# Limiting how many indirect row DMAs the Pool queue has outstanding in the expert dispatch and return

A Trainium2 kernel in raw Bass, reviewed for correctness before it was run.

## The reference

~~~python
import numpy as np
import jax
import jax.numpy as jnp
def _softmax(x, axis=-1):
    return jax.nn.softmax(x, axis=axis)
def _gelu(x):
    return jax.nn.gelu(x, approximate=True)
def _silu(x):
    return jax.nn.silu(x)
def _sigmoid(x):
    return jax.nn.sigmoid(x)
def _layernorm(x, axis=-1, eps=1e-05):
    m = jnp.mean(x, axis=axis, keepdims=True)
    v = jnp.var(x, axis=axis, keepdims=True)
    return (x - m) / jnp.sqrt(v + eps)
def _scatter_add(tgt, idx, src, axis=0):
    return tgt.at[idx].add(src)
def _segment_sum(src, seg, n):
    return jax.ops.segment_sum(src, seg, n)
kernel_name = 'mk_conv_attn_hybrid_d2_conv_nchw512_r4_80571e'
def setup_inputs(seed: int=0):
    np.random.seed(seed)
    _w = jnp.asarray
    def _rec_inputs():
        import jax
        import jax.numpy as jnp
        _gk = jax.random.key(seed)
        x = -0.0002928 + 1 * jax.random.normal(jax.random.fold_in(_gk, 1), (8, 128, 32, 32), jnp.float32)
        return x
    x = _rec_inputs()
    def _L0_conv_setup():
        import jax, jax.numpy as jnp
        import numpy as np
        NUM_HEADS = 8
        HEAD_DIM = 16
        SCALE = HEAD_DIM ** (-0.5)
        key = jax.random.key(seed)
        k_x, k_wp, k_bp, k_wo, k_bo = jax.random.split(key, 5)
        C = 128
        inner = NUM_HEADS * HEAD_DIM
        return {'x': jax.random.normal(k_x, (8, C, 32, 32), dtype=jnp.float32), 'w_proj': jax.random.normal(k_wp, (C, 3 * inner), dtype=jnp.float32) * C ** (-0.5), 'b_proj': jax.random.normal(k_bp, (3 * inner,), dtype=jnp.float32) * 0.02, 'w_out': jax.random.normal(k_wo, (inner, C), dtype=jnp.float32) * inner ** (-0.5), 'b_out': jax.random.normal(k_bo, (C,), dtype=jnp.float32) * 0.02}
    _L0_conv_all = _L0_conv_setup()
    _L0_conv_in = {k: v for k, v in _L0_conv_all.items() if k in ('w_proj', 'b_proj', 'w_out', 'b_out')}
    del _L0_conv_all
    def _L1_attn_setup():
        import jax, jax.numpy as jnp
        import numpy as np
        Q_THRESH = 0.25
        K_THRESH = 0.25
        V_THRESH = 0.3
        MASK_THRESH = 0.1
        NEG_INF = -1000000000.0
        def _spike(u, threshold):
            return (u >= threshold).astype(u.dtype)
        key = jax.random.key(seed)
        k1, k2, k3, k4 = jax.random.split(key, 4)
        B, L, D = (4, 1024, 128)
        x_seq = jax.random.normal(k1, (B, L, D), dtype=jnp.float32)
        Wq = jax.random.normal(k2, (D, D), dtype=jnp.float32) / np.sqrt(D)
        Wk = jax.random.normal(k3, (D, D), dtype=jnp.float32) / np.sqrt(D)
        Wv = jax.random.normal(k4, (D, D), dtype=jnp.float32) / np.sqrt(D)
        return {'x_seq': x_seq, 'Wq': Wq, 'Wk': Wk, 'Wv': Wv}
    _L1_attn_all = _L1_attn_setup()
    _L1_attn_in = {k: v for k, v in _L1_attn_all.items() if k in ('Wq', 'Wk', 'Wv')}
    del _L1_attn_all
    def _L1_ffn_setup():
        import jax, jax.numpy as jnp
        import numpy as np
        E, D, H = (8, 128, 512)
        B, N = (8, 128)
        key = jax.random.key(seed)
        ks = jax.random.split(key, 4)
        def init(k, shape, fan_in):
            return jax.random.normal(k, shape, jnp.float32) * (1.0 / np.sqrt(fan_in))
        return {'x': jax.random.normal(ks[0], (B, N, D), jnp.float32), 'Wr': init(ks[1], (D, E), D), 'br': jnp.zeros((E,), jnp.float32), 'W1': init(ks[2], (E, D, H), D), 'b1': jnp.zeros((E, H), jnp.float32), 'W2': init(ks[3], (E, H, D), H), 'b2': jnp.zeros((E, D), jnp.float32)}
    _L1_ffn_all = _L1_ffn_setup()
    _L1_ffn_in = {k: v for k, v in _L1_ffn_all.items() if k in ('Wr', 'br', 'W1', 'b1', 'W2', 'b2')}
    del _L1_ffn_all
    return {'x': x, 'L0_conv_w_proj': _L0_conv_in['w_proj'], 'L0_conv_b_proj': _L0_conv_in['b_proj'], 'L0_conv_w_out': _L0_conv_in['w_out'], 'L0_conv_b_out': _L0_conv_in['b_out'], 'L1_attn_Wq': _L1_attn_in['Wq'], 'L1_attn_Wk': _L1_attn_in['Wk'], 'L1_attn_Wv': _L1_attn_in['Wv'], 'L1_ffn_Wr': _L1_ffn_in['Wr'], 'L1_ffn_br': _L1_ffn_in['br'], 'L1_ffn_W1': _L1_ffn_in['W1'], 'L1_ffn_b1': _L1_ffn_in['b1'], 'L1_ffn_W2': _L1_ffn_in['W2'], 'L1_ffn_b2': _L1_ffn_in['b2']}
def reference(x, L0_conv_w_proj, L0_conv_b_proj, L0_conv_w_out, L0_conv_b_out, L1_attn_Wq, L1_attn_Wk, L1_attn_Wv, L1_ffn_Wr, L1_ffn_br, L1_ffn_W1, L1_ffn_b1, L1_ffn_W2, L1_ffn_b2):
    import jax
    import jax.numpy as jnp
    def _L0_conv_ref(x, w_proj, b_proj, w_out, b_out):
        import jax, jax.numpy as jnp
        import numpy as np
        NUM_HEADS = 8
        HEAD_DIM = 16
        SCALE = HEAD_DIM ** (-0.5)
        B, C, H, W = x.shape
        N = H * W
        tokens = x.reshape(B, C, N).transpose(0, 2, 1)
        qkv = (tokens @ w_proj + b_proj).reshape(B, N, NUM_HEADS, 3 * HEAD_DIM)
        q, k, v = jnp.split(qkv, 3, axis=-1)
        attn = jnp.einsum('bihd,bjhd->bijh', q, k) * SCALE
        attn = jax.nn.softmax(attn, axis=2)
        res = jnp.einsum('bijh,bjhd->bihd', attn, v).reshape(B, N, NUM_HEADS * HEAD_DIM)
        out = res @ w_out + b_out + tokens
        return out.transpose(0, 2, 1).reshape(B, C, H, W)
    def _L1_attn_ref(x_seq, Wq, Wk, Wv):
        import jax, jax.numpy as jnp
        import numpy as np
        Q_THRESH = 0.25
        K_THRESH = 0.25
        V_THRESH = 0.3
        MASK_THRESH = 0.1
        NEG_INF = -1000000000.0
        def _spike(u, threshold):
            return (u >= threshold).astype(u.dtype)
        B, L, D = x_seq.shape
        u_q = jnp.einsum('bld,ed->ble', x_seq, Wq)
        u_k = jnp.einsum('bld,ed->ble', x_seq, Wk)
        u_v = jnp.einsum('bld,ed->ble', x_seq, Wv)
        s_q = _spike(u_q, Q_THRESH)
        s_k = _spike(u_k, K_THRESH)
        s_v = _spike(u_v, V_THRESH)
        score = jnp.einsum('bld,bmd->blm', s_q, s_k)
        causal = jnp.triu(jnp.ones((L, L), dtype=bool), k=1)
        score = jnp.where(causal, NEG_INF, score)
        router_mask = (score > MASK_THRESH).astype(x_seq.dtype)
        out_spike = jnp.einsum('blm,bmd->bld', router_mask, s_v)
        return out_spike
    def _L1_ffn_ref(x, Wr, br, W1, b1, W2, b2):
        import jax, jax.numpy as jnp
        import numpy as np
        E, D, H = (8, 128, 512)
        B, N = (8, 128)
        b, n, d = x.shape
        xt = x.reshape(-1, d)
        route_prob = jax.nn.softmax(xt.astype(jnp.float32) @ Wr + br, axis=-1)
        routes = jnp.argmax(route_prob, axis=-1)
        p_max = jnp.max(route_prob, axis=-1)
        def expert_step(acc, inp):
            w1, bb1, w2, bb2, e = inp
            h = jax.nn.gelu(xt @ w1 + bb1, approximate=False)
            y = h @ w2 + bb2
            return (acc + y * (routes == e)[:, None].astype(y.dtype), None)
        out, _ = jax.lax.scan(expert_step, jnp.zeros_like(xt), (W1, b1, W2, b2, jnp.arange(E)))
        out = out * (p_max / jax.lax.stop_gradient(p_max))[:, None]
        return out.reshape(b, n, d)
    def _gn(v, G=32, eps=1e-05):
        B_, C_, H_, W_ = v.shape
        g = v.reshape(B_, G, C_ // G, H_, W_)
        m = jnp.mean(g, axis=(2, 3, 4), keepdims=True)
        s = jnp.var(g, axis=(2, 3, 4), keepdims=True)
        return ((g - m) / jnp.sqrt(s + eps)).reshape(v.shape)
    def _ln_c(v, eps=1e-06):
        m = jnp.mean(v, axis=1, keepdims=True)
        s = jnp.var(v, axis=1, keepdims=True)
        return (v - m) / jnp.sqrt(s + eps)
    def _ln_t(v, eps=1e-05):
        m = jnp.mean(v, axis=-1, keepdims=True)
        s = jnp.var(v, axis=-1, keepdims=True)
        return (v - m) / jnp.sqrt(s + eps)
    def _to_tokens(v):
        B_, C_, H_, W_ = v.shape
        return v.reshape(B_, C_, H_ * W_).transpose(0, 2, 1)
    def _from_tokens(t, like):
        B_, C_, H_, W_ = like.shape
        return t.transpose(0, 2, 1).reshape(B_, C_, H_, W_)
    x = _L0_conv_ref(x, L0_conv_w_proj, L0_conv_b_proj, L0_conv_w_out, L0_conv_b_out)
    t = _to_tokens(x)
    t = t + _L1_attn_ref(_ln_t(t), L1_attn_Wq, L1_attn_Wk, L1_attn_Wv)
    t = t + _L1_ffn_ref(_ln_t(t), L1_ffn_Wr, L1_ffn_br, L1_ffn_W1, L1_ffn_b1, L1_ffn_W2, L1_ffn_b2)
    x = _from_tokens(t, x)
    return x
_drawn_inputs = setup_inputs
def setup_inputs(seed=0):
    import zlib
    import numpy as np
    out = dict(_drawn_inputs(seed))
    spreads = {'L1_ffn_br': (0.0, 0.8), 'L1_ffn_b1': (0.0, 2.0), 'L1_ffn_b2': (0.0, 2.0)}
    factors = {'L1_ffn_Wr': 8.0, 'L1_ffn_W1': 8.0, 'L1_ffn_W2': 8.0}
    for name, (base, spread) in spreads.items():
        noise = np.random.default_rng([zlib.crc32(name.encode()), seed]).standard_normal(out[name].shape)
        drawn = base * np.exp(spread * noise) if base else spread * noise
        out[name] = jnp.asarray(drawn.astype(out[name].dtype))
    for name, factor in factors.items():
        out[name] = (out[name] * factor).astype(out[name].dtype)
    return out
~~~

## The kernel before

This version passed the check below.

Parts that the change does not touch are left out, as marked.

~~~python
import concourse.bass as bass
from concourse import mybir
from contextlib import ExitStack
F32 = mybir.dt.float32
BF16 = mybir.dt.bfloat16
I32 = mybir.dt.int32
U32 = mybir.dt.uint32
ALU = mybir.AluOpType
ACT = mybir.ActivationFunctionType
AX = mybir.AxisListType
B, C, N = 8, 128, 1024
HEADS, DH = 8, 16
G = 2
HG = HEADS // G
GROWS = HG * DH
P = 128
KT = N // P
HALF = N // 2
TILES = B * KT
QK_SCALE = DH ** -0.5
Q_THRESH, K_THRESH, V_THRESH, MASK_THRESH = 0.25, 0.25, 0.3, 0.1
LN_EPS = 1e-5
E, HID = 8, 512
HC = HID // P
PORTIONS = (6, 2)
assert sum(PORTIONS) == B
SLOTS = sum(n * KT + E - 1 for n in PORTIONS)
SECOND = PORTIONS[0] * KT + E - 1
def portion(h):
    tiles = PORTIONS[h] * KT
    return PORTIONS[h], tiles, sum(PORTIONS[:h]) * KT, tiles + E - 1, h * SECOND
PARTS = 3
RUNS = [(0, 0, 3), (0, 1, 2), (0, 2, 1)]
KROWS = DH * sum(n for _, _, n in RUNS)
MROWS = 2
MAX_RUNS = [(0, 1, 2), (0, 2, 1)]
MAX_ROWS = DH * sum(n for _, _, n in MAX_RUNS)
STACK_DMAS = 2 * len(RUNS)
TWIN_DMAS = 4 * len(MAX_RUNS)
STEPS = B * G
ITEMS = KT * 2 * HG
S_BANKS, M_SLOTS = 3, 2
S_KINDS = ("score", "proj", "back", "mturn")
M_KINDS = ("max", "v", "oturn", "out")
PV_LAG = 7
COPY_AT = (35, 3)
EARLY, LANE = 7, 41
PROBS = 4
# ... lines 49 to 98 left out
ORDER = job_order()
S_USE = {job: n for n, job in enumerate(j for j in ORDER if j[0] in S_KINDS)}
M_USE = {job: n for n, job in enumerate(j for j in ORDER if j[0] in M_KINDS)}
def score_place(i):
    return i // (KT * HG), i // HG % KT, i % HG
def attention_kernel(nc, sb, psum, sem, x, w_proj, b_proj, w_out, b_out, t_all, mv, ident, identb, parts_dram):
# ... lines 105 to 156 left out
    W_DMAS = 2 + 2 * G
    N_MADE = 2 + G
    N_CONST = 2 + G + 2
    N_PERM = 3
    PARTS_DMAS = 2 * G
# ... lines 162 to 511 left out
def variances(dve, mv, std, h, s_var):
    _, HT, T0, _, _ = portion(h)
    dve.tensor_scalar(std[:, :], mv[:, T0:T0 + HT, 1], LN_EPS, None, ALU.add).then_inc(s_var, 1)
def roots(act, std, s_var, s_std):
    act.wait_ge(s_var, 1)
# ... lines 517 to 520 left out
def normalise(eng, out, t_all, mv, rstd, h, n):
    _, _, T0, _, _ = portion(h)
    return eng.tensor_scalar(out, tile_of(t_all, n + T0), mv[:, bass.ds(n + T0, 1), 0],
                             rstd[:, bass.ds(n, 1)], ALU.subtract, ALU.mult)
BANKS = 8
MASKS = [(m, lo, min(lo + HALF, N)) for m in range(KT) for lo in range(m * P, N, HALF)]
TURN_SPIKE = [("turn", (j,)) for j in range(2)] + [("spike", (s, half)) for s in range(2) for half in range(2)]
SPIKE_V = [("spike_v", (j,)) for j in range(2)]
COUNT = [("count", (j,)) for j in range(4)]
MASK = [("mask", m) for m in MASKS]
SPIKE_FIRST = TURN_SPIKE + SPIKE_V
SPIKE_BODY = MASK + TURN_SPIKE + COUNT + SPIKE_V
SPIKE_LAST = MASK + COUNT
# ... lines 534 to 539 left out
def spike_kernel(nc, sb, psum, sem, h, w_t, wq, wk, wv, t_all, mv, stats, mv_batch, mv_b, ident, sync_too, gpsimd_too):
    HB, HT, T0, _, _ = portion(h)
    std = sb("std", [P, HT], F32)
    rstd = sb("rstd", [P, HT], F32)
# ... lines 544 to 563 left out
    with nc.Block() as block:
# ... lines 565 to 664 left out
        def _(dve):
            def statistics(b, counted):
# ... lines 667 to 669 left out
                for k in range(KT):
                    last = dve.bn_stats(stats[:, k, :], tile_of(t_all, b * KT + (T0 + k)))
                last.then_inc(s_stat, 1)
                dve.wait_ge(s_stat, b * 3 + 1)
# ... lines 674 to 677 left out
                dve.wait_ge(s_stat, b * 3 + 2)
                dve.tensor_copy(mv_b[:, bass.ds(b * KT + T0, KT), :], mv_batch[:, :, :]).then_inc(s_stat, 1)
            def use(b, n, kind, args):
                i, _ = spike_use(b, n)
# ... lines 682 to 700 left out
                elif kind == "count":
                    tiles = t_all[:, bass.ds(b * KT + (T0 + args[0] * 2), 2), :]
                    dve.tensor_tensor(tiles, tiles, ps[:, 0:2 * C].rearrange("p (q c) -> p q c", c=C),
                                      ALU.add).then_inc(s_empty[i], 1)
# ... lines 705 to 722 left out
def routing_kernel(nc, sb, psum, sem, h, wr, br, t_all, z_all, mv, ident, pos, pos_out, slot_expert, slot_start, gain,
                   gpsimd_too):
    HB, HT, T0, HS, S0 = portion(h)
    std = sb("std_r", [P, HT], F32)
    rstd = sb("rstd_r", [P, HT], F32)
# ... lines 728 to 769 left out
    with nc.Block() as block:
# ... lines 771 to 790 left out
        def _(pe):
            pe.wait_ge(s_w, 32)
            for n in range(2 * HB + 1):
                if n < 2 * HB:
# ... lines 795 to 797 left out
                    for q in range(4):
                        mm = pe.transpose(ps_t[n % 2][:, q * P:(q + 1) * P], z_all[:, T0 + 4 * n + q, :], ident[:, :])
                    mm.then_inc(s_turn, 1)
                if n:
# ... lines 802 to 823 left out
        def _(dve):
# ... lines 825 to 834 left out
            with dve.Fori(0, HB) as b:
                for k in range(KT):
                    normalise(dve, tile_of(z_all, b * KT + (T0 + k)), t_all, mv, rstd, h, b * KT + k).then_inc(s_z, 1)
            dve.wait_ge(s_w, 32)
            dve.wait_ge(s_c, 8)
# ... lines 840 to 849 left out
            step(dve.reciprocal(col[4][:, :], col[3][:, :]))
            step(dve.tensor_tensor(gain[:, T0:T0 + HT], col[3][:, :], col[4][:, :], ALU.mult))
            step(dve.tensor_tensor(prob[:, :, :], work[:, :, :], over_e(col[3][:, :]), ALU.is_ge))
            step(dve.tensor_tensor(work[:, :, :], prob[:, :, :], rank[:, :].unsqueeze(1).broadcast_to([P, HT, E]),
                                   ALU.mult))
            step(dve.tensor_reduce(col[5][:, :], work[:, :, :], AX.X, ALU.max))
            dve.tensor_tensor(chosen[:, :, :], work[:, :, :], over_e(col[5][:, :]), ALU.is_ge).then_inc(s_chosen, 1)
            dve.wait_ge(s_sum, 2)
            step(dve.tensor_copy(count[:, :, :], ps_count[:, :].rearrange("p (t e) -> p e t", e=E)))
            step(dve.tensor_tensor_scan(upto[:, :, :].rearrange("p e t -> p (e t)"),
                                        keep[:, :, :].rearrange("p e t -> p (e t)"),
                                        count[:, :, :].rearrange("p e t -> p (e t)"), 0.0, ALU.mult, ALU.add))
            step(dve.tensor_scalar(total_i[:, :], upto[:, :, HT - 1], float(P - 1), None, ALU.add))
            step(dve.tensor_scalar(tiles_i[:, :], total_i[:, :], 7, None, ALU.arith_shift_right))
            step(dve.tensor_copy(tiles_e[:, :], tiles_i[:, :]))
            step(dve.tensor_tensor_scan(end_e[:, :], ones_e[:, :], tiles_e[:, :], 0.0, ALU.mult, ALU.add))
            step(dve.tensor_tensor(total[:, :], end_e[:, :], tiles_e[:, :], ALU.subtract))
            step(dve.tensor_scalar(base_e[:, :], total[:, :], float(P), float(S0 * P), ALU.mult, ALU.add))
            step(dve.tensor_tensor(upto[:, :, :], upto[:, :, :], count[:, :, :], ALU.subtract))
            step(dve.tensor_tensor(count[:, :, :], upto[:, :, :], base_e[:, :].unsqueeze(2).broadcast_to([P, E, HT]),
                                   ALU.add))
            step(dve.tensor_tensor(upto[:, :, :], count[:, :, :], ps_before[:, :].rearrange("p (t e) -> p e t", e=E),
                                   ALU.add))
            step(dve.tensor_tensor(work[:, :, :], upto[:, :, :].rearrange("p e t -> p t e"), chosen[:, :, :], ALU.mult))
            step(dve.tensor_reduce(col[0][:, :], work[:, :, :], AX.X, ALU.add))
            dve.tensor_copy(pos[:, T0:T0 + HT], col[0][:, :])
            step(dve.tensor_scalar(pos_out[:, T0:T0 + HT], col[0][:, :], float(-S0 * P), None, ALU.add))
            step(dve.tensor_tensor(past[:, :, :], slot_no[:, :].unsqueeze(2).broadcast_to([P, HS, E]),
                                   end_e[:, :].unsqueeze(1).broadcast_to([P, HS, E]), ALU.is_ge))
            step(dve.tensor_reduce(slot_f[:, :], past[:, :, :], AX.X, ALU.add))
            dve.tensor_scalar(slot_expert[:, S0:S0 + HS], slot_f[:, :], float(E - 1), None, ALU.min)
            step(dve.tensor_scalar(slot_start[:, S0:S0 + HS], slot_f[:, :], float(E - 1), float(HID), ALU.min, ALU.mult))
def expert_kernel(nc, sb, psum, sem, weights, s_ew, s_sent, s_early, ident, slot_expert, slot_start, rows_in, rows_out,
                  gpsimd_too):
    w1_sb, b1_sb, w2_sb, b2_sb = weights
    w2_flat = w2_sb[:, :, :, :].rearrange("p e k c -> p (e k c)")
    RING = 4
    x_in = sb("x_in", [P, RING, C], F32)
    xt = sb("xt", [P, 2, P], F32)
    w1_of = sb("w1_of", [P, 2, HID], F32)
    b1_of = sb("b1_of", [P, 2, HC], F32)
    hid_t = sb("hid_t", [P, 2, HID], F32)
    y = sb("y", [P, RING, C], F32)
    ps_x = [psum(f"ps_x{i}", [P, HALF], F32) for i in range(2)]
    ps_h = [psum(f"ps_h{i}", [P, HALF], F32) for i in range(2)]
    ps_y = [psum(f"ps_y{i}", [P, HALF], F32) for i in range(2)]
    s_x = [sem(f"e_x{i}") for i in range(RING)]
    s_turn = sem("e_turn")
    s_xt = sem("e_xt")
    s_up = sem("e_up")
    s_w1 = sem("e_w1")
    s_gelu = sem("e_gelu")
    s_down = sem("e_down")
    s_y = sem("e_y")
    s_st = [sem(f"e_st{i}") for i in range(RING)]
    AHEAD = 6
    assert (SLOTS - AHEAD) % RING == 0
    ROUNDS = (SLOTS - AHEAD) // RING
    TURNOVER = (SECOND + 3 - AHEAD) // RING
    assert (SECOND + 3 - AHEAD) % RING == 0
    FETCH = (SECOND - 3 - AHEAD) // RING
    def rounds(i, n):
        return i + n // RING
    with nc.Block() as block:
        @block.sync
        def _(sp):
            def row(s):
                return s * P if isinstance(s, int) else sp.snap(s * P)
            def load(s, r, turned=None):
                first = row(s)
                if turned is not None:
                    sp.wait_ge(s_turn, turned)
                sp.dma_start(x_in[:, r, :], rows_in[bass.ds(first, P), :]).then_inc(s_x[r], 16)
            def store(s, r, h):
                first = row(s - portion(h)[4])
                sp.wait_ge(s_y, s + 1)
                sp.dma_start(rows_out[h][bass.ds(first, P), :], y[:, r, :]).then_inc(s_st[r], 16)
            sp.wait_ge(s_sent[0], 16 * portion(0)[1])
            for s in range(RING):
                load(s, s)
            for s in range(1, AHEAD):
                load(s + 3, (s + 3) % RING, s)
                if s >= 3:
                    store(s - 3, (s - 3) % RING, 0)
            def round_of(i, h):
                for j in range(RING):
                    n = AHEAD + j
                    load(i * RING + (n + 3), (n + 3) % RING, i * RING + n)
                    store(i * RING + (n - 3), (n - 3) % RING, h)
            with sp.Fori(0, FETCH) as i:
                round_of(i, 0)
            sp.wait_ge(s_sent[1], 16 * portion(1)[1])
            with sp.Fori(FETCH, TURNOVER) as i:
                round_of(i, 0)
            for r in range(RING):
                sp.wait_ge(s_st[r], 16 * len(range(r, SECOND, RING)))
            sp.sem_inc(s_early, 1)
            with sp.Fori(TURNOVER, ROUNDS - 1) as i:
                round_of(i, 1)
            for s in range(SLOTS - RING, SLOTS):
                if s + 3 <= SLOTS:
                    load(s + 3, (s + 3) % RING, s)
                store(s - 3, (s - 3) % RING, 1)
            for s in range(SLOTS - 3, SLOTS):
                store(s, s % RING, 1)
            for r in range(RING):
                sp.wait_ge(s_st[r], 16 * len(range(r, SLOTS, RING)))
        @block.gpsimd
        def _(pool):
            gpsimd_too(pool)
        @block.tensor
        def _(pe):
            def turn(s, n, i):
                pe.wait_ge(s_x[n % RING], rounds(i, n) * 16 + 16)
                if n >= 2:
                    pe.wait_ge(s_xt, s - 1)
                pe.transpose(ps_x[n % 2][:, 0:P], x_in[:, n % RING, :], ident[:, :]).then_inc(s_turn, 1)
            def start_of(s):
                return pe.value_load(slot_start[0:1, bass.ds(s, 1)], min_val=0, max_val=(E - 1) * HID)
            def up(s, n):
                pe.wait_ge(s_w1, s + 1)
                pe.wait_ge(s_xt, s + 1)
                if n >= 2:
                    pe.wait_ge(s_gelu, s - 1)
                for k in range(HC):
                    mm = pe.matmul(ps_h[n % 2][:, k * P:(k + 1) * P], w1_of[:, n % 2, k * P:(k + 1) * P],
                                   xt[:, n % 2, :], start=True, stop=True)
                mm.then_inc(s_up, 1)
            def down(s, n, start):
                pe.wait_ge(s_gelu, s + 1)
                if n >= 2:
                    pe.wait_ge(s_y, s - 1)
                for k in range(HC):
                    mm = pe.matmul(ps_y[n % 2][:, 0:C], hid_t[:, n % 2, k * P:(k + 1) * P],
                                   w2_flat[:, bass.ds(start + k * C, C)], start=(k == 0), stop=(k == HC - 1))
                mm.then_inc(s_down, 1)
            pe.wait_ge(s_ew, 64)
            turn(0, 0, 0)
            up(0, 0)
            turn(1, 1, 0)
            regs = [pe.alloc_register(f"start{k}") for k in range(AHEAD + 2)]
            def bodies(s, n, i, count):
                pe.load(regs[0:count], slot_start[0:1, bass.ds(s - 1, count)])
                start = [pe.snap(regs[j], min_val=0, max_val=(E - 1) * HID) for j in range(count)]
                for j in range(count):
                    up(s + j, n + j)
                    turn(s + (j + 1), n + (j + 1), i)
                    down(s + (j - 1), n + (j - 1), start[j])
            bodies(1, 1, 0, AHEAD - 1)
            with pe.Fori(0, ROUNDS) as i:
                bodies(i * RING + AHEAD, AHEAD, i, RING)
            s = SLOTS - 1
            down(s, s, start_of(s))
        @block.scalar
        def _(act):
            def gelu(s, n):
                act.wait_ge(s_up, s + 1)
                if n >= 2:
                    act.wait_ge(s_down, s - 1)
                for k in range(HC):
                    last = act.activation(hid_t[:, n % 2, k * P:(k + 1) * P], ps_h[n % 2][:, k * P:(k + 1) * P], ACT.Gelu,
                                          bias=b1_of[:, n % 2, k:k + 1])
                last.then_inc(s_gelu, 1)
            for s in range(AHEAD):
                gelu(s, s)
            with act.Fori(0, ROUNDS) as i:
                for j in range(RING):
                    gelu(i * RING + (AHEAD + j), AHEAD + j)
        @block.vector
        def _(dve):
            regs = [dve.alloc_register(f"expert{k}") for k in range(AHEAD + 2)]
            def experts(s, n, count):
                back = min(n, 2)
                dve.load(regs[0:back + count], slot_expert[0:1, bass.ds(s - back, back + count)])
                return {j - back: dve.snap(regs[j], min_val=0, max_val=E - 1) for j in range(back + count)}
            def weights_of(s, n, e):
                if n >= 2:
                    dve.wait_ge(s_up, s - 1)
                    dve.wait_ge(s_gelu, s - 1)
                dve.tensor_copy(b1_of[:, n % 2, :], tile_of(b1_sb, e))
                dve.tensor_copy(w1_of[:, n % 2, :], tile_of(w1_sb, e)).then_inc(s_w1, 1)
            def copy_xt(s, n):
                dve.wait_ge(s_turn, s + 1)
                dve.tensor_copy(xt[:, n % 2, :], ps_x[n % 2][:, 0:P]).then_inc(s_xt, 1)
            def result(s, n, i, e):
                dve.wait_ge(s_down, s + 1)
                if n >= RING:
                    dve.wait_ge(s_st[n % RING], rounds(i, n) * 16)
                dve.tensor_tensor(y[:, n % RING, :], ps_y[n % 2][:, 0:C], tile_of(b2_sb, e), ALU.add).then_inc(s_y, 1)
            dve.wait_ge(s_ew, 64)
            def bodies(s, n, i, count):
                of = experts(s, n, count)
                for j in range(count):
                    weights_of(s + j, n + j, of[j])
                    copy_xt(s + j, n + j)
                    if n + j >= 2:
                        result(s + (j - 2), n + (j - 2), i, of[j - 2])
            bodies(0, 0, 0, 1)
            bodies(1, 1, 0, AHEAD - 1)
            with dve.Fori(0, ROUNDS) as i:
                bodies(i * RING + AHEAD, AHEAD, i, RING)
            s = SLOTS - 1
            of = experts(s, s, 1)
            result(s - 1, s - 1, 0, of[-1])
            result(s, s, 0, of[0])
def scatter(pool, h, t, z_all, pos, rows_in, s_sent):
    pool.indirect_dma_start(rows_in, bass.IndirectOffsetOnAxis(ap=pos[:, t:t + 1], axis=0),
                            z_all[:, t, :], None).then_inc(s_sent[h], 16)
def gather(pool, h, z_all, pos_out, rows_out, s_sent, s_back):
    _, HT, T0, _, _ = portion(h)
    pool.wait_ge(s_sent[h], 16 * HT)
    for t in range(T0, T0 + HT):
        pool.indirect_dma_start(z_all[:, t, :], None, rows_out[h],
                                bass.IndirectOffsetOnAxis(ap=pos_out[:, t:t + 1], axis=0)).then_inc(s_back[t // KT], 16)
def result_kernel(nc, sb, psum, sem, z_all, t_all, gain, ident, out, s_back, gpsimd_too):
    RING = 4
    out_t = sb("out_t", [P, RING, HALF], F32)
    ps = [psum(f"ps_out{i}", [P, HALF], F32) for i in range(RING)]
    s_add = sem("o_add")
    s_ot = sem("o_turn")
    s_oc = sem("o_copy")
    s_out = [sem(f"o_out{i}") for i in range(RING)]
    with nc.Block() as block:
        @block.gpsimd
        def _(pool):
            gpsimd_too(pool)
        @block.vector
        def _(dve):
            for t in range(TILES):
                dve.wait_ge(s_back[t // KT], 16 * KT)
                dve.scalar_tensor_tensor(out=t_all[:, t, :], in0=z_all[:, t, :], scalar=gain[:, t:t + 1],
                                         in1=t_all[:, t, :], op0=ALU.mult, op1=ALU.add).then_inc(s_add, 1)
        @block.tensor
        def _(pe):
            for n in range(2 * B):
                pe.wait_ge(s_add, 4 * (n + 1))
                if n >= RING:
                    pe.wait_ge(s_oc, n - RING + 1)
                for q in range(4):
                    mm = pe.transpose(ps[n % RING][:, q * P:(q + 1) * P], t_all[:, 4 * n + q, :], ident[:, :])
                mm.then_inc(s_ot, 1)
        @block.scalar
        def _(act):
            for n in range(2 * B):
                act.wait_ge(s_ot, n + 1)
                if n >= RING:
                    act.wait_ge(s_out[n % RING], 16 * (n // RING))
                act.activation(out_t[:, n % RING, :], ps[n % RING][:, :], ACT.Copy).then_inc(s_oc, 1)
        @block.sync
        def _(sp):
            for n in range(2 * B):
                sp.wait_ge(s_oc, n + 1)
                sp.dma_start(out[n // 2, :, n % 2 * HALF:(n % 2 + 1) * HALF],
                             out_t[:, n % RING, :]).then_inc(s_out[n % RING], 16)
            for r in range(RING):
                sp.wait_ge(s_out[r], 16 * len(range(r, 2 * B, RING)))
def build(nc, x, w_proj, b_proj, w_out, b_out, wq, wk, wv, wr, br, w1, b1, w2, b2, out):
    rows_in = nc.dram_tensor("rows_in", [(SLOTS + 1) * P, C], F32).ap()
    rows_out = [nc.dram_tensor(f"rows_out{h}", [portion(h)[3] * P, C], F32).ap() for h in range(2)]
    parts_dram = nc.dram_tensor("parts_dram", [2, 2, G, 3, GROWS, N], BF16).ap()
    def allocators(ctx, tag=""):
        return (lambda n, s, d: ctx.enter_context(nc.sbuf_tensor(n + tag, s, d)),
                lambda n, s, d: ctx.enter_context(nc.psum_tensor(n + tag, s, d)),
                lambda n: ctx.enter_context(nc.semaphore(n + tag)))
    with ExitStack() as top:
        sb, _, sem = allocators(top)
        t_all = sb("t_all", [P, TILES, C], F32)
        ident = sb("ident", [P, P], F32)
        identb = sb("identb", [P, P], BF16)
        stats = sb("stats", [P, KT, 6], F32)
        mv_batch = sb("mv_batch", [P, KT, 2], F32)
        mv_a = sb("mv_a", [P, TILES, 2], F32)
        mv_b = sb("mv_b", [P, TILES, 2], F32)
        with ExitStack() as ctx:
            attention_kernel(nc, *allocators(ctx), x, w_proj, b_proj, w_out, b_out, t_all, mv_a, ident, identb,
                             parts_dram)
        zeros = sb("zeros", [P, C], F32)
        w_t = sb("w_t", [P, 3, C], F32)
        z_all = sb("z_all", [P, TILES, C], F32)
        pos = sb("pos", [P, TILES], U32)
        pos_out = sb("pos_out", [P, TILES], U32)
        gain = sb("gain", [P, TILES], F32)
        slot_expert = sb("slot_expert", [P, SLOTS], I32)
        slot_start = sb("slot_start", [P, SLOTS], I32)
        w1_sb = sb("w1_sb", [P, E, HID], F32)
        w2_sb = sb("w2_sb", [P, E, HC, C], F32)
        b1_sb = sb("b1_sb", [P, E, HC], F32)
        b2_sb = sb("b2_sb", [P, E, C], F32)
        s_ew = sem("e_w")
        s_clear = sem("e_clear")
        s_zero = sem("e_zero")
        s_early = sem("e_early")
        s_sent = [sem(f"e_sent{h}") for h in range(2)]
        s_back = [sem(f"e_back{b}") for b in range(B)]
        def clear_and_load(sp):
            sp.wait_ge(s_clear, 1)
            sp.dma_start(rows_in.rearrange("(s p) c -> p s c", p=P),
                         zeros[:, :].unsqueeze(1).broadcast_to([P, SLOTS + 1, C])).then_inc(s_zero, 16)
            sp.dma_start(w1_sb[:, :, :], w1.rearrange("e c h -> c e h")).then_inc(s_ew, 16)
            sp.dma_start(w2_sb[:, :, :, :], w2.rearrange("e (k p) c -> p e k c", p=P)).then_inc(s_ew, 16)
            sp.dma_start(b1_sb[:, :, :], b1.rearrange("e (k p) -> p e k", p=P),
                         allow_slow_non_contiguous=True).then_inc(s_ew, 16)
            sp.dma_start(b2_sb[:, :, :], b2.partition_broadcast(P)).then_inc(s_ew, 16)
        def clear_zeros(pool):
            pool.memset(zeros[:, :], 0.0).then_inc(s_clear, 1)
        sent_beside = portion(0)[1] * 3 // 5
        def send_first(pool):
            pool.wait_ge(s_zero, 16)
            for t in range(sent_beside):
                scatter(pool, 0, t, z_all, pos, rows_in, s_sent)
        def send_rest(pool):
            for t in range(sent_beside, portion(0)[1]):
                scatter(pool, 0, t, z_all, pos, rows_in, s_sent)
        for h in range(2):
            with ExitStack() as ctx:
                spike_kernel(nc, *allocators(ctx, f"_{h}"), h, w_t, wq, wk, wv, t_all, mv_a, stats, mv_batch, mv_b, ident,
                             clear_and_load if h == 0 else lambda sp: None, send_first if h else clear_zeros)
            with ExitStack() as ctx:
                routing_kernel(nc, *allocators(ctx, f"_{h}"), h, wr, br, t_all, z_all, mv_b, ident, pos, pos_out,
                               slot_expert, slot_start, gain, send_rest if h else lambda pool: None)
        def send_second_fetch_first(pool):
            for t in range(portion(0)[1], TILES):
                scatter(pool, 1, t, z_all, pos, rows_in, s_sent)
            pool.wait_ge(s_early, 1)
            gather(pool, 0, z_all, pos_out, rows_out, s_sent, s_back)
        with ExitStack() as ctx:
            expert_kernel(nc, *allocators(ctx), (w1_sb, b1_sb, w2_sb, b2_sb), s_ew, s_sent, s_early, ident, slot_expert,
                          slot_start, rows_in, rows_out, send_second_fetch_first)
        with ExitStack() as ctx:
            result_kernel(nc, *allocators(ctx), z_all, t_all, gain, ident, out, s_back,
                          lambda pool: gather(pool, 1, z_all, pos_out, rows_out, s_sent, s_back))
_INS = ['x', 'L0_conv_w_proj', 'L0_conv_b_proj', 'L0_conv_w_out', 'L0_conv_b_out', 'L1_attn_Wq', 'L1_attn_Wk',
        'L1_attn_Wv', 'L1_ffn_Wr', 'L1_ffn_br', 'L1_ffn_W1', 'L1_ffn_b1', 'L1_ffn_W2', 'L1_ffn_b2']
def kernel(**inputs):
    import numpy as _np
    import concourse.bacc as _bacc
    from concourse.bass_utils import run_bass_kernel_spmd as _run
    nc = _bacc.Bacc("TRN2", target_bir_lowering=False, num_devices=1)
    arrays, args = {}, []
    for name in _INS:
        a = _np.ascontiguousarray(inputs[name])
        if name == 'x':
            a = a.reshape(B, C, N)
        arrays[f"in_{name}"] = a
        args.append(nc.dram_tensor(f"in_{name}", a.shape, mybir.dt.from_np(a.dtype), kind="ExternalInput").ap())
    args.append(nc.dram_tensor("out_0", (B, C, N), F32, kind="ExternalOutput").ap())
    build(nc, *args)
    r = _run(nc, [arrays], core_ids=[0])
    return r.results[0]["out_0"].reshape(B, C, 32, 32)
~~~

## The change

The token rows are sent to expert order with one indirect DMA per 128-row tile and fetched back the same way, all issued from GpSimd. The change paces both streams so that at most two such DMAs are outstanding: before tile `t` is issued, Pool waits until tile `t - 2` has completed. It reuses the completion semaphores that already exist, `s_sent[h]` for the scatter and `s_back[b]` for the gather. This bounds the descriptors queued on the software ring without changing the data flow.

~~~diff
--- before.py
+++ after.py
@@ -1052,14 +1052,19 @@
             of = experts(s, s, 1)
             result(s - 1, s - 1, 0, of[-1])
             result(s, s, 0, of[0])
 def scatter(pool, h, t, z_all, pos, rows_in, s_sent):
+    _, _, T0, _, _ = portion(h)
+    if t >= T0 + 2:
+        pool.wait_ge(s_sent[h], 16 * (t - T0 - 1))
     pool.indirect_dma_start(rows_in, bass.IndirectOffsetOnAxis(ap=pos[:, t:t + 1], axis=0),
                             z_all[:, t, :], None).then_inc(s_sent[h], 16)
 def gather(pool, h, z_all, pos_out, rows_out, s_sent, s_back):
     _, HT, T0, _, _ = portion(h)
     pool.wait_ge(s_sent[h], 16 * HT)
     for t in range(T0, T0 + HT):
+        if t >= T0 + 2:
+            pool.wait_ge(s_back[(t - 2) // KT], 16 * ((t - 2) % KT + 1))
         pool.indirect_dma_start(z_all[:, t, :], None, rows_out[h],
                                 bass.IndirectOffsetOnAxis(ap=pos_out[:, t:t + 1], axis=0)).then_inc(s_back[t // KT], 16)
 def result_kernel(nc, sb, psum, sem, z_all, t_all, gain, ident, out, s_back, gpsimd_too):
     RING = 4
~~~

## The check

The check is the build for the chip, then a run in the instruction-level simulator with its race detector on. The run must end, and the outputs must be finite and agree with the reference within bounds. The ways it can end:

A. it passes
B. a data race: two accesses to the same memory (SBUF, PSUM or DRAM) that nothing orders, a PSUM bank conflict among them
C. a semaphore race: a wait that different increments can meet, or an increment or clear that is not ordered with a wait and can change what the wait sees
D. deadlock or hang: instructions wait on each other for ever, whether the build finds the cycle, the simulator stops, or the run times out
E. NaN or inf turns up in an output or on the way
F. wrong values: finite, but they differ from the reference by more than the check allows
G. a read of memory that was never written or still holds another tile's data, or an access out of bounds
H. the build refuses the kernel: no space, an operand or instruction that the hardware rules do not allow, or a check of the builder such as low-precision accumulation
I. the chip stops the program with an error

## The review, before the run

**What changed.** Only Pool waits were added. No wait, increment, address or buffer was removed or moved, so every ordering of data that held before still holds. The question is whether the new waits are satisfiable and whether each is met by one definite set of increments.

**Satisfiable.**
- In `scatter`, with k = t - T0, k DMAs have been issued when the wait asks for 16(k-1). That many increments always arrive.
- `sent_beside` is 48*3//5 = 28, so `send_rest` starts at t = 28. It asks for 16*27 after 28 issues, which is fine.
- For h = 1, T0 = 48 and t = 50 asks for 16 on `s_sent[1]` after two issues.
- In `gather`, t % 8 == 1 asks `s_back` of the previous batch for 16*8, and all eight have been issued. No wait asks for more than has been issued.
- In the expert block, SP waits for `s_sent[1]` to reach 256. Pool's pacing depends only on its own DMAs, and `s_early` is waited for only after the second scatter. There is no cycle.

**Data.**
- `gather` overwrites `z_all` only after `pool.wait_ge(s_sent[h], 16 * HT)`, a full total.
- `rows_in` is read after the totals 16*48 and 16*16. `rows_out[0]` is read after `s_early`, which follows the `s_st` totals.
- `t_all` is updated after `s_back[t // KT]` reaches 16*KT, also a full total.
- The first scatter follows `s_zero`. Shapes, offsets, dtypes and arithmetic are untouched.

**Which increments meet the new waits.** This place deserves the least trust. Take `scatter` for h = 0.
- Tiles 0 and 1 are issued with no wait, and both add 16 to `s_sent[0]`. At t = 2 Pool executes `wait_ge(s_sent[0], 16)`.
- Thirty-two increments are outstanding, and any 16 satisfy the wait: tile 0's sixteen, tile 1's sixteen, or for instance 9 and 7.
- At t = 3 the target is 32 with 48 issued. Even if tile 0 has landed, tiles 1 and 2 compete for the remaining 16. Every later trip has the same form: target 16(k-1), issued 16k.

Issuing both from the Pool queue does not settle this. The Trainium skill's page "DMA: Bandwidth & Descriptors" says that a DMA's sixteen increments come from engines that finish independently. It adds that two DMAs in flight on one semaphore can satisfy a wait meant for the first, and it prescribes one semaphore per in-flight slot.

`gather` repeats the pattern. At t = T0 + 2, `s_back[T0 // KT]` is asked for 16 with 32 outstanding. At t % 8 == 0 the target is 112 with 128 issued. Only t % 8 == 1 is a full total.

The rest of the code avoids this form. `s_x`, `s_st` and `s_out` are lists with one semaphore per ring slot, and reuse of a slot is gated. The visible shared DMA semaphores (`s_ew` at 64, `s_sent` at 16*HT, `s_back` at 16*KT) are waited for only at the total of everything issued.

No data depends on the intermediate waits, so values would stay right. A detector that judges the wait itself would still report it, first in `send_first` during the second spike kernel. The remaining way to pass is that the detector treats DMAs of one software queue as completing in order.

**Chances.** A 21%, B 2%, C 72%, D 2%, E 0.5%, F 0.5%, G 0.5%, H 1%, I 0.5%.

Forecast: C

## The result

The version failed with a semaphore race.

~~~text
SemaphoreRace: Pool (I-11576) waits for semaphore $135 e_sent0 >= 16, which can be met by Pool (I-11570) (incremented it to 16) and also by Pool (I-11573) (incremented it to 32): on hardware the wait may pass after either.
~~~

## The repair

A later version passed the same check. Against the failing version:

~~~diff
--- before.py
+++ after.py
@@ -918,33 +918,33 @@
             def load(s, r, turned=None):
                 first = row(s)
                 if turned is not None:
                     sp.wait_ge(s_turn, turned)
                 sp.dma_start(x_in[:, r, :], rows_in[bass.ds(first, P), :]).then_inc(s_x[r], 16)
             def store(s, r, h):
                 first = row(s - portion(h)[4])
                 sp.wait_ge(s_y, s + 1)
                 sp.dma_start(rows_out[h][bass.ds(first, P), :], y[:, r, :]).then_inc(s_st[r], 16)
-            sp.wait_ge(s_sent[0], 16 * portion(0)[1])
+            all_sent(sp, s_sent, 0)
             for s in range(RING):
                 load(s, s)
             for s in range(1, AHEAD):
                 load(s + 3, (s + 3) % RING, s)
                 if s >= 3:
                     store(s - 3, (s - 3) % RING, 0)
             def round_of(i, h):
                 for j in range(RING):
                     n = AHEAD + j
                     load(i * RING + (n + 3), (n + 3) % RING, i * RING + n)
                     store(i * RING + (n - 3), (n - 3) % RING, h)
             with sp.Fori(0, FETCH) as i:
                 round_of(i, 0)
-            sp.wait_ge(s_sent[1], 16 * portion(1)[1])
+            all_sent(sp, s_sent, 1)
             with sp.Fori(FETCH, TURNOVER) as i:
                 round_of(i, 0)
             for r in range(RING):
                 sp.wait_ge(s_st[r], 16 * len(range(r, SECOND, RING)))
             sp.sem_inc(s_early, 1)
             with sp.Fori(TURNOVER, ROUNDS - 1) as i:
                 round_of(i, 1)
             for s in range(SLOTS - RING, SLOTS):
                 if s + 3 <= SLOTS:
@@ -1046,48 +1046,52 @@
                         result(s + (j - 2), n + (j - 2), i, of[j - 2])
             bodies(0, 0, 0, 1)
             bodies(1, 1, 0, AHEAD - 1)
             with dve.Fori(0, ROUNDS) as i:
                 bodies(i * RING + AHEAD, AHEAD, i, RING)
             s = SLOTS - 1
             of = experts(s, s, 1)
             result(s - 1, s - 1, 0, of[-1])
             result(s, s, 0, of[0])
+def all_sent(eng, s_sent, h):
+    for w in range(2):
+        eng.wait_ge(s_sent[h][w], 16 * (portion(h)[1] // 2))
 def scatter(pool, h, t, z_all, pos, rows_in, s_sent):
     _, _, T0, _, _ = portion(h)
-    if t >= T0 + 2:
-        pool.wait_ge(s_sent[h], 16 * (t - T0 - 1))
+    n = t - T0
+    if n >= 2:
+        pool.wait_ge(s_sent[h][n % 2], 16 * (n // 2))
     pool.indirect_dma_start(rows_in, bass.IndirectOffsetOnAxis(ap=pos[:, t:t + 1], axis=0),
-                            z_all[:, t, :], None).then_inc(s_sent[h], 16)
+                            z_all[:, t, :], None).then_inc(s_sent[h][n % 2], 16)
 def gather(pool, h, z_all, pos_out, rows_out, s_sent, s_back):
     _, HT, T0, _, _ = portion(h)
-    pool.wait_ge(s_sent[h], 16 * HT)
+    all_sent(pool, s_sent, h)
     for t in range(T0, T0 + HT):
         if t >= T0 + 2:
-            pool.wait_ge(s_back[(t - 2) // KT], 16 * ((t - 2) % KT + 1))
+            pool.wait_ge(s_back[t % 2], 16 * (t // 2))
         pool.indirect_dma_start(z_all[:, t, :], None, rows_out[h],
-                                bass.IndirectOffsetOnAxis(ap=pos_out[:, t:t + 1], axis=0)).then_inc(s_back[t // KT], 16)
+                                bass.IndirectOffsetOnAxis(ap=pos_out[:, t:t + 1], axis=0)).then_inc(s_back[t % 2], 16)
 def result_kernel(nc, sb, psum, sem, z_all, t_all, gain, ident, out, s_back, gpsimd_too):
     RING = 4
     out_t = sb("out_t", [P, RING, HALF], F32)
     ps = [psum(f"ps_out{i}", [P, HALF], F32) for i in range(RING)]
     s_add = sem("o_add")
     s_ot = sem("o_turn")
     s_oc = sem("o_copy")
     s_out = [sem(f"o_out{i}") for i in range(RING)]
     with nc.Block() as block:
         @block.gpsimd
         def _(pool):
             gpsimd_too(pool)
         @block.vector
         def _(dve):
             for t in range(TILES):
-                dve.wait_ge(s_back[t // KT], 16 * KT)
+                dve.wait_ge(s_back[t % 2], 16 * (t // 2 + 1))
                 dve.scalar_tensor_tensor(out=t_all[:, t, :], in0=z_all[:, t, :], scalar=gain[:, t:t + 1],
                                          in1=t_all[:, t, :], op0=ALU.mult, op1=ALU.add).then_inc(s_add, 1)
         @block.tensor
         def _(pe):
             for n in range(2 * B):
                 pe.wait_ge(s_add, 4 * (n + 1))
                 if n >= RING:
                     pe.wait_ge(s_oc, n - RING + 1)
                 for q in range(4):
@@ -1138,20 +1142,20 @@
         slot_start = sb("slot_start", [P, SLOTS], I32)
         w1_sb = sb("w1_sb", [P, E, HID], F32)
         w2_sb = sb("w2_sb", [P, E, HC, C], F32)
         b1_sb = sb("b1_sb", [P, E, HC], F32)
         b2_sb = sb("b2_sb", [P, E, C], F32)
         s_ew = sem("e_w")
         s_clear = sem("e_clear")
         s_zero = sem("e_zero")
         s_early = sem("e_early")
-        s_sent = [sem(f"e_sent{h}") for h in range(2)]
-        s_back = [sem(f"e_back{b}") for b in range(B)]
+        s_sent = [[sem(f"e_sent{h}{w}") for w in range(2)] for h in range(2)]
+        s_back = [sem(f"e_back{w}") for w in range(2)]
         def clear_and_load(sp):
             sp.wait_ge(s_clear, 1)
             sp.dma_start(rows_in.rearrange("(s p) c -> p s c", p=P),
                          zeros[:, :].unsqueeze(1).broadcast_to([P, SLOTS + 1, C])).then_inc(s_zero, 16)
             sp.dma_start(w1_sb[:, :, :], w1.rearrange("e c h -> c e h")).then_inc(s_ew, 16)
             sp.dma_start(w2_sb[:, :, :, :], w2.rearrange("e (k p) c -> p e k c", p=P)).then_inc(s_ew, 16)
             sp.dma_start(b1_sb[:, :, :], b1.rearrange("e (k p) -> p e k", p=P),
                          allow_slow_non_contiguous=True).then_inc(s_ew, 16)
             sp.dma_start(b2_sb[:, :, :], b2.partition_broadcast(P)).then_inc(s_ew, 16)
~~~

## Which parts matter

Each of these was run through the same check:

- only the part of the repair at lines 1084 to 1084 (from `dve.wait_ge(s_back[t // KT], 16 * KT)`) of the failing version: failed with a semaphore race, as before
- the repair without its part at lines 1084 to 1084 (from `dve.wait_ge(s_back[t // KT], 16 * KT)`) of the failing version: was refused by the build ("IndexError: list index out of range /   line 1205, in kernel: build(nc, *args) /   line 1188, in build: result_kernel(nc, *allocators(ctx), z_all, t_all, gain, ident, out, s_back,")

## Why

**The fault.** `scatter` puts every DMA of a portion on one semaphore, `.then_inc(s_sent[h], 16)`. It then waits at an intermediate count: `pool.wait_ge(s_sent[h], 16 * (t - T0 - 1))`. At trip `t`, with `T0 = 0`, the DMAs 0 to `t - 1` have been issued and promise 16·t. The target is 16·(t - 1), one DMA short of everything issued.

**How the message arises.** A target of 16 on `e_sent0` occurs only at `t = 2`, since 16·(2 - 0 - 1) = 16 and later targets are larger. `sent_beside` is 28, so this trip is in `send_first`.

Tiles 0 and 1 were issued before it without a pacing wait. They are therefore the two increments named, I-11570 to 16 and I-11573 to 32, and I-11576 is the instruction that waits. No wait lies between the two DMAs, and being issued from Pool one after the other does not order their completions. Either can bring the count to 16. The wait is meant to say that tile 0 is done, and it cannot say so.

Later trips have the same form, and so does the gather. `16 * ((t - 2) % KT + 1)` on `s_back[(t - 2) // KT]` asks for 16 when 32 have been issued, or for 112 when 128 have been issued. The gather's waits stand later in the code than the reported one, and no run above reports them.

**The repair.** `s_sent[h]` becomes a pair indexed by `n % 2`, with the wait `pool.wait_ge(s_sent[h][n % 2], 16 * (n // 2))`. Before trip `n`, exactly `n // 2` DMAs have been issued on that semaphore. The target is now everything issued on it. DMA `n` is issued only after that wait, so within a portion one DMA at most is in flight per semaphore.

The gather gets the same form with `s_back[t % 2]` and `16 * (t // 2)`. This cures the fault rather than hiding it: each wait now names tile `t - 2`, and within a portion the bound of two in flight holds.

**Lines that follow from it.** `all_sent` replaces the single total because the increments are now split, 24 DMAs per semaphore for the first portion and 8 for the second. The new allocations supply the pairs.

The DVE line becomes `dve.wait_ge(s_back[t % 2], 16 * (t // 2 + 1))`. Within a portion, tile `t + 2` is issued only after Pool has seen tile `t` complete, so that count means tile `t`.

**What the part runs decide.** The DVE line alone still fails with a semaphore race, so it is not the cure. The repair without it is refused with `IndexError: list index out of range`. `s_back` then has two entries, and the old index `t // KT` reaches 2 at `t = 16`. So the old line cannot stay once `s_back` is regrouped.

The version before the change passed with no pacing waits, so dropping the added waits also removes the race, at the price of the bound.

**Not settled.** The runs do not separate the scatter half of the repair from the gather half. Keeping the old `s_back` and its DVE wait, with the pacing removed from `gather` and the scatter repaired, is not run.

In the repair's gather, tiles 48 and 49 reuse the pair `s_back` without a pacing wait. The printed lines do not show what keeps them apart from tiles 46 and 47, which belong to the previous block. The check passed there.

## On a chip

The wait can pass early on a chip too: the Trainium skill's "DMA: Bandwidth & Descriptors" says that a DMA's engines finish independently and that two DMAs in flight on one semaphore can fill each other's count. Here that would loosen the limit of two outstanding DMAs but should not corrupt values, because the printed code guards the reads of what these DMAs write with a full total such as `16 * HT` or `16 * KT`. Whether the looser limit would ever trouble the Pool queue is shown by nothing above.

## The review in hindsight

The review was right in letter and in place. The deciding step was to compare the target of each new wait with the number issued at that point: "Thirty-two increments are outstanding, and any 16 satisfy the wait". It also placed the first report in `send_first`, where the code has the only wait for 16 on `s_sent[0]`.

It kept apart two questions that are easy to merge: whether any data depends on the wait, and whether the wait itself is ambiguous. It found the data safe and still forecast a semaphore race.

The doubt it left open, that the detector might take DMAs of one software queue as completing in order, is answered by the message. Both incrementers and the waiter are on Pool, and the race was still reported. No real flaw shows in the argument.

## What to carry to other kernels

When a change adds a wait on a DMA semaphore, count the increments already issued on it at that point. If the target is smaller than that count and neither earlier waits nor a drain ordered the DMAs, several of them can meet it, even when one engine issued them all. To pace DMAs to a depth of two, use one semaphore per slot. Then check that each reuse of a slot, the first ones of a later loop included, stands behind a wait or a drain that covers everything issued on it, and that every other waiter has been moved to the new semaphores and counts, as the refused partial repair shows.
